# A change to a kernel

A Trainium2 kernel in raw Bass. Each change is traced through the code before it is run; then its result is given, and at the end why.

## The inputs

From the reference program:

~~~python
kernel_name = 'mk_flamingo_gated_d1_seqx_r2_9a6f6f'
~~~

The reference program's inputs, by name, type and shape:

~~~text
x: float32 [4, 1024, 1024]
ctx_1024: float32 [4, 1024, 512]
g_xattn: float32 [1]
g_ffn: float32 [1]
L0_xattn_in_proj_w: float32 [1024, 512]
L0_xattn_conv_w: float32 [1024, 1, 4]
L0_xattn_conv_b: float32 [1024]
L0_xattn_x_proj_w: float32 [64, 1024]
L0_xattn_dt_proj_w: float32 [1024, 32]
L0_xattn_dt_proj_b: float32 [1024]
L0_xattn_A_log: float32 [1024, 16]
L0_xattn_D: float32 [1024]
L0_ffn_router_w: float32 [1024, 16]
L0_ffn_router_b: float32 [16]
L0_ffn_expert_w: float32 [1024, 1024]
L0_ffn_expert_b: float32 [1024]
~~~

## The kernel

This version passes the check below. Parts that the changes do not touch are left out, as marked.

~~~python
from contextlib import ExitStack
import numpy as np
import concourse.bass as bass
from concourse import mybir
ALU = mybir.AluOpType
ACT = mybir.ActivationFunctionType
AX = mybir.AxisListType
F32 = mybir.dt.float32
U32 = mybir.dt.uint32
P = 128
B, L, D = 4, 1024, 1024
DM = 512
KC = DM // P
E = D // P
NS = 16
R = 32
TAPS = 4
HB = 2
T = L // HB
TT = T // P
NC = B * HB
NX = 16
TOPK = B * L // NX
EPS = 1e-5
GN = 2
GQ = NS // GN
G = E * GQ
NST = 4
BITS = 30
HALO = TAPS - 1
IN_SLOT = [s - G for s in (1, 4, 8, 11, 14, 18, 21, 25)]
XIN_SLOT = [s + 7 for s in IN_SLOT]
CONV_SLOT = [s + 8 for s in IN_SLOT]
SILU_SLOT, XP_SLOT, LOW_SLOT = [37 - G], [s - G for s in (38, 39, 40, 41)], [47 - G]
DTP_SLOT = [GQ * e - 16 for e in range(E)]
SP_SLOT = [GQ * e - 9 for e in range(E)]
REST_SLOT = [s + 1 for s in SP_SLOT]
DT_SLOT = [s + 2 for s in SP_SLOT]
DIAG_SLOT = [GQ * e + 4 for e in range(E)]
SKIP_SLOT = [GQ * e + 7 for e in range(E)]
SZ_SLOT = [9, 41]
Y_SLOT = [s + 4 for s in SKIP_SLOT]
YT_SLOT = [17, 22] + [s + 1 for s in Y_SLOT[2:]]
RES_SLOT = [s + 7 for s in YT_SLOT]
LN2_SLOT = [80 + 14 * t for t in range(TT)]
RS_SLOT = [s + 1 for s in LN2_SLOT]
XF_SLOT = [s + 6 for s in LN2_SLOT]
XFP_SLOT = [s + 7 * f + 1 for s in XF_SLOT for f in range(2)]
XFT_SLOT = [s + 6 for s in XFP_SLOT]
LG_SLOT = [s + 1 for s in XFT_SLOT]
SMI_SLOT, EXP_SLOT, SMO_SLOT = [LG_SLOT[-1] + 4], [LG_SLOT[-1] + 9], [LG_SLOT[-1] + 10]
def at(slots, g, began):
    return [(i, s // G) for i, s in enumerate(slots) if s % G == g and s // G <= began]
def n(b, o, K, k):
    return b * (HB * K) + (o * K + k)
def wait(eng, sem, value):
    if not (isinstance(value, int) and value <= 0):
        eng.wait_ge(sem, value)
def mamba_moe(nc, x, ctxT, g_xattn, g_ffn, winT, conv_w, conv_b, xpT, dtpT, dt_b, a_log, dvec,
              router_w, router_b, expert_w, expert_b, consts, row_masks, out):
    with ExitStack() as ctx:
        def sb(name, shape, dt=F32):
            return ctx.enter_context(nc.sbuf_tensor(name, shape, dt))
        def bank(name):
            return ctx.enter_context(nc.psum_tensor(name, [P, 512], F32))
        def sem(name):
            return ctx.enter_context(nc.semaphore(name))
        bc_dram = nc.dram_tensor("bc_scratch", [NC + 1, 2 * NS, T], F32, kind="Internal").ap()
        x2_dram = nc.dram_tensor("x2_scratch", [NC, P, TT, D], F32, kind="Internal").ap()
        xfT_dram = nc.dram_tensor("xfT_scratch", [NC, TT, P, E * P], F32, kind="Internal").ap()
# ... lines 71 to 88 left out
        mhalf = sb("mhalf", [P, B, E])
        ctx_sb = sb("ctx_sb", [P, KC, T])
        xt = sb("xt", [P, TT, D])
        sz = sb("sz", [P, E // 2, T])
        xin = [sb(f"xin{i}", [P, HALO + T]) for i in range(2)]
        halo = sb("halo", [P, E, HALO])
        u = [sb(f"u{i}", [P, E, T]) for i in range(2)]
        sp3 = sb("sp3", [P, 3, T])
        dt = [sb(f"dt{i}", [P, T]) for i in range(2)]
        dtu = [sb(f"dtu{i}", [P, T]) for i in range(2)]
        y = sb("y", [P, T])
        xpr = sb("xpr", [2 * R, T])
        bbc = sb("bbc", [P, NS, T])
        cbc = sb("cbc", [P, NS, T])
        decay = [sb(f"decay{i}", [P, GN, T]) for i in range(NST)]
        states = [sb(f"states{i}", [P, GN, T]) for i in range(NST)]
        carry = sb("carry", [P, E, NS])
        xr = [sb(f"xr{i}", [P, D]) for i in range(2)]
        xfT = sb("xfT", [P, E // 2, P])
        stats = [sb(f"stats{i}", [P, TT, 2, 6]) for i in range(2)]
        mv1 = sb("mv1", [P, B, E, 2])
        ve1 = sb("ve1", [P, B, E])
        ln1 = sb("ln1", [P, B, 2, E])
        cur = sb("cur", [P, 2, E])
        mv2 = sb("mv2", [P, TT, 2])
# ... lines 114 to 116 left out
        nb2 = sb("nb2", [P, TT])
        lg = sb("lg", [P, TT, NX])
        mx = sb("mx", [P, TT])
        sm = sb("sm", [P, TT])
        rc = sb("rc", [P, TT])
        S_tok = sb("S_tok", [P, TT, NC, NX])
        small = sb("small", [P, 16])
        bits = sb("bits", [P, 4], U32)
        coef = sb("coef", [P, TT, NC])
        pA = [bank("pA0"), bank("pA1")]
        pD = bank("pD")
        pY = [bank("pY0"), bank("pY1")]
        pT = bank("pT")
        pF = bank("pF")
        pL = bank("pL")
        s_w = sem("weights_in")
        s_c = sem("constants_ready")
        s_ctx = sem("context_in")
        s_dtp = [sem("dtp0_in"), sem("dtp1_in")]
        s_win = [sem("win0_in"), sem("win1_in")]
        s_x = sem("x_in")
        s_bcw = sem("bc_written")
        s_bcq = [sem(f"bc{q}_in") for q in range(GQ)]
        s_x2w = sem("x2_written")
        s_xfw = sem("xfT_written")
# ... lines 142 to 154 left out
        s_sp = sem("softplus_pieces")
# ... lines 156 to 178 left out
        s_pc = sem("dt_chain")
        s_dt = sem("dt_ready")
        s_hc = sem("states_times_c")
        s_x2 = sem("x2_ready")
        s_srt = sem("scores_turned")
        s_b = sem("search_step")
        s_cnt = sem("counts_summed")
        s_sel = sem("selection_step")
        s_sp2 = sem("selection_sums")
        s_mask = sem("masks_in")
        s_big = sem("expert_matrix_in")
        s_lx = [sem(f"xfT_in{t}") for t in range(TT)]
        s_l2 = [sem(f"x2_in{t}") for t in range(TT)]
        s_mm = sem("expert_product")
        s_o1 = sem("product_biased")
        s_o = sem("tile_done")
        s_out = [sem(f"out{t}_written") for t in range(TT)]
        block = ctx.enter_context(nc.Block())
        NW = 11
        EXP_LN = "natural_log_exp_and_others"
        def state_of(o, g):
            return states[g % NST]
        stage = [t[:].rearrange("p s t -> p (s t)") for t in decay]
        x_rows = x.rearrange("(b h) t d -> b (h t) d", h=HB)
        def eT(e):
            return slice(e * P, (e + 1) * P)
        ebias = cbc[:, 0:2, :].rearrange("p a t -> p (a t)")
        masks = cbc[:, 2, 0:2 * P + NC]
        same_expert = masks[:, 0:P]
        earlier = masks[:, P:2 * P]
        seg_of = masks[:, 2 * P:2 * P + NC]
        lt = [sz[:, 2 * i:2 * i + 2, :].rearrange("p a t -> p (a t)") for i in range(2)] + [xr[0][:], xr[1][:]]
        x2t = [xt[:, t, :] for t in range(TT)]
        ot = [u[1][:, 2 * t:2 * t + 2, :].rearrange("p a t -> p (a t)") for t in range(TT)]
        pC = [(pA[0], pA[1]), (pY[0], pY[1]), (pT, pF), (pD, pL)]
        wexp = bbc[:].rearrange("p (k a) t -> p k (a t)", k=E)
        srt = decay[0][:, 0, :]
        junk = decay[0][:, 1, :]
        gtm = decay[1][:, 0, :]
        eqm = decay[1][:, 1, :]
        cum = states[0][:, 0, :]
        sele = states[0][:, 1, :]
        ones = states[1][:, 0, :]
        @block.sync
        def _(sp):
            def w(dst, src):
                sp.dma_start(dst, src).then_inc(s_w, 16)
            def load_ctx(b, o):
                wait(sp, s_in, n(b, o, E, 0))
                sp.dma_start(ctx_sb[:], ctxT[b * HB + o]).then_inc(s_ctx, 16)
            def load_win(b, o, j):
                wait(sp, s_in, n(b, o, E, j - 1))
                sp.dma_start(win[j % 2][:], winT[j]).then_inc(s_win[j % 2], 16)
            def store_x2(b, o):
                wait(sp, s_x2, n(b, o, E, E))
                sp.dma_start(x2_dram[b * HB + o], xt[:]).then_inc(s_x2w, 16)
            def load_dtp(b, o, e):
                wait(sp, s_dtm, n(b, o, E, e - 1))
                sp.dma_start(dtp[e % 2][:], dtpT[e]).then_inc(s_dtp[e % 2], 16)
            def load_gate(b, o, part):
                wait(sp, s_y, n(b, o, E, part * (E // 2)))
                h = o % HB
                src = x_rows[b + o // HB].rearrange("(e p) d -> p e d", p=P)[
                    :, part * (E // 2):(part + 1) * (E // 2), h * T:(h + 1) * T]
                sp.dma_start(sz[:], src).then_inc(s_zx, 16)
            def load_stage(j):
                wait(sp, s_ln1, 2 * (j - 1) + 1)
                for t in range(TT):
                    k = j * TT + t
                    sp.dma_start(stage[t], x_rows[k // E, (k % E) * P:(k % E + 1) * P, :]).then_inc(s_stage[t], 16)
            def load_x(b, o):
                wait(sp, s_x2w, n(b, o, 16, 0))
                sp.dma_start(xt[:], x[b * HB + o].rearrange("(t p) d -> p t d", p=P)).then_inc(s_x, 16)
            def load_xr(b, o, t):
                wait(sp, s_xfp, n(b, o, 2 * TT, 2 * (t - 1)))
                sp.dma_start(xr[t % 2][:], x2_dram[b * HB + o, :, t, :]).then_inc(s_xr[t % 2], 16)
            def store_xfT(b, o, f):
                wait(sp, s_xfT, n(b, o, 2 * TT, f + 1))
                half_of = slice((f % 2) * 512, (f % 2 + 1) * 512)
                sp.dma_start(xfT_dram[b * HB + o, f // 2, :, half_of], xfT[:].rearrange("p k t -> p (k t)")).then_inc(s_xfw, 16)
            def store_bc(b, o):
                wait(sp, s_low, n(b, o, 1, 1))
                sp.dma_start(bc_dram[b * HB + o], xpr[R:2 * R, :]).then_inc(s_bcw, 16)
                wait(sp, s_bcw, n(b, o, 16, 16))
            def load_bc(b, o, q):
                wait(sp, s_hc, n(b, o - 1, G, (E - 1) * GQ + q + 1))
                for k, dst in ((0, bbc), (NS, cbc)):
                    src = bc_dram[b * HB + o, k + GN * q:k + GN * (q + 1), :].rearrange("s t -> (s t)")
                    src = src.rearrange("(a f) -> a f", a=1).broadcast_to([P, GN * T])
                    sp.dma_start(dst[:, GN * q:GN * (q + 1), :].rearrange("p s t -> p (s t)"), src) \
                        .then_inc(s_bcq[q], 16)
            WIN_SLOT = [IN_SLOT[j] - G + 1 for j in (E - 2, E - 1)] + [IN_SLOT[j] + 1 for j in range(E - 2)]
            GATE_SLOT = [s - 6 for s in SZ_SLOT]
            ST_SLOT = [9 + G]
            LX_SLOT = [9]
            XR_SLOT = [9 + G] * 2 + [XFP_SLOT[1] + 1, XFP_SLOT[3] + 1]
            XFW_SLOT = [s + 1 for s in XFT_SLOT]
            CTX_SLOT = [IN_SLOT[-1] - G + 1]
            BC_SLOT = [LOW_SLOT[0] + 1]
            DTW_SLOT = [DTP_SLOT[e] - 15 for e in range(E)]
            BCQ_SLOT = [q - GQ for q in range(GQ)]
# ... lines 280 to 300 left out
            def half(b, o, began):
                for g in range(G):
                    side(b, o, g, began)
# ... lines 304 to 323 left out
            load_dtp(0, 0, 2)
            load_dtp(0, 0, 3)
            for q in range(GQ):
                load_bc(0, 0, q)
            for h in range(HB):
                half(0, h, h)
            with sp.Fori(1, B) as b:
                for h in range(HB):
                    half(b, h, 2)
            for h in range(HB):
                for g in range(G):
                    for i, k in at(ST_SLOT, g, 2):
                        if k > h:
                            store_x2(B, h - k)
                            sp.wait_ge(s_x2w, n(B, 0, 16, 0))
                    for i, k in at(XR_SLOT, g, 2):
                        if k > h:
                            load_xr(B, h - k, i)
                    for i, k in at(XFW_SLOT, g, 2):
                        if k > h:
                            store_xfT(B, h - k, i)
            for q in range(GQ):
                sp.wait_ge(s_bcq[q], n(B, 0, 32, 32))
            sp.dma_start(wexp, expert_w.rearrange("(k p) f -> p k f", p=P)).then_inc(s_big, 16)
            sp.dma_start(ebias, expert_b.rearrange("(a f) -> a f", a=1).broadcast_to([P, D])).then_inc(s_big, 16)
            sp.dma_start(masks, row_masks).then_inc(s_mask, 16)
            sp.wait_ge(s_x2w, n(B, 0, 16, 0))
            sp.wait_ge(s_xfw, n(B, 0, 16 * 2 * TT, 0))
            sp.wait_ge(s_xfp, n(B, 0, 2 * TT, 0))
            sp.wait_ge(s_y, n(B, 0, E, 0))
            def load_tile(c, t, k):
                wait(sp, s_mm, k - (TT - 1))
                sp.dma_start(lt[t], xfT_dram[c, t]).then_inc(s_lx[t], 16)
                wait(sp, s_o, k - (TT - 1))
                sp.dma_start(x2t[t], x2_dram[c, :, t, :]).then_inc(s_l2[t], 16)
            def store_tile(c, t, k):
                sp.wait_ge(s_o, k + 1)
                sp.dma_start(out[c, t * P:(t + 1) * P, :], ot[t]).then_inc(s_out[t], 16)
            for t in range(TT):
                load_tile(0, t, t)
            with sp.Fori(1, NC) as c:
                for t in range(TT):
                    store_tile(c - 1, t, (c - 1) * TT + t)
# ... lines 367 to 369 left out
            for t in range(TT):
                sp.wait_ge(s_out[t], 16 * NC)
        @block.tensor
        def _(pe):
            def inproj(b, o, j, part):
                ks = range(part * (KC // 2), (part + 1) * (KC // 2))
                if part == 0:
                    inproj_waits(b, o, j)
                for k in ks:
                    mm = pe.matmul(pA[j % 2][:], win[j % 2][:, k, :], ctx_sb[:, k, :], start=(k == 0), stop=(k == KC - 1))
                if part == 1:
                    mm.then_inc(s_in, 1)
            def inproj_waits(b, o, j):
                wait(pe, s_ctx, n(b, o, 16, 16))
                wait(pe, s_win[j % 2], n(b, o, 16 * E // 2, 16 * (j // 2 + 1)))
                wait(pe, s_xin, n(b, o, E, j - 1))
                if j == 0:
                    wait(pe, s_low, n(b, o, 1, 0))
            def xproj(b, o, part):
                if part == 0:
                    wait(pe, s_u, n(b, o, 1, 1))
                    wait(pe, s_xin, n(b, o, E, E))
                for e in range(part * 2, part * 2 + 2):
                    mm = pe.matmul(pA[0][0:2 * R, :], xp[:, e, :], u[o % 2][:, e, :], start=(e == 0), stop=(e == E - 1))
                if part == 3:
                    mm.then_inc(s_xp, 1)
            def dtproj(b, o, e):
                wait(pe, s_low, n(b, o, 1, 1))
                wait(pe, s_dtp[e % 2], n(b, o, 16 * E // 2, 16 * (e // 2 + 1)))
                wait(pe, s_sp, n(b, o, E, e))
                pe.matmul(pD[:], dtp[e % 2][:], xpr[0:R, :], start=True, stop=True).then_inc(s_dtm, 1)
            def sum_states(b, o, g):
                e = g // GQ
                wait(pe, s_hc, n(b, o, G, g + 1))
                if g % GQ == 0:
                    wait(pe, s_y, n(b, o, E, e - 1))
                for i in range(GN):
                    mm = pe.matmul(pY[e % 2][:], ident, state_of(o, g)[:, i, :],
                                   start=(g % GQ == 0 and i == 0), stop=False)
                mm.then_inc(s_ns, 1)
            def add_skip(b, o, e):
                wait(pe, s_diag, n(b, o, E, e + 1))
                pe.matmul(pY[e % 2][:], ddiag[e % 2][:], u[o % 2][:, e, :], start=False, stop=True).then_inc(s_skip, 1)
            def turn_y(b, o, e):
                wait(pe, s_y, n(b, o, E, e + 1))
                wait(pe, s_x2, n(b, o, E, e))
                if e == 0:
                    wait(pe, s_x, n(b, o, 16, 16))
                pe.matmul(pT[:].rearrange("p (t d) -> p t d", t=TT), ident, xt[:, :, eT(e)], start=True, stop=False)
                for t in range(TT):
                    mm = pe.matmul(pT[:, eT(t)], y[:, eT(t)], tgid[:], start=False, stop=(t == TT - 1))
                mm.then_inc(s_yT, 1)
            def turn_xf(b, o, f):
                t = f // 2
                wait(pe, s_xf, n(b, o, TT, t + 1))
                wait(pe, s_xfT, n(b, o, 2 * TT, f))
                for k in range(4):
                    mm = pe.transpose(pF[:, eT(k)], xr[t % 2][:, eT(4 * (f % 2) + k)], ident)
                mm.then_inc(s_xfp, 1)
            def logits(b, o, f):
                t = f // 2
                wait(pe, s_xfT, n(b, o, 2 * TT, f + 1))
                if f == 0:
                    wait(pe, s_sm, n(b, o - 1, 6, 1))
                for k in range(4):
                    mm = pe.matmul(pL[:, t * NX:(t + 1) * NX], xfT[:, k, :], rw[:, 4 * (f % 2) + k, :],
                                   start=(f % 2 == 0 and k == 0), stop=(f % 2 == 1 and k == 3))
                mm.then_inc(s_lgm, 1)
            def side(b, o, g, began):
                for e, k in at(SKIP_SLOT, g, began):
                    add_skip(b, o - k, e)
                for j, k in at(IN_SLOT, g, began):
                    inproj(b, o - k, j, 0)
                for j, k in at([s + 1 for s in IN_SLOT], g, began):
                    inproj(b, o - k, j, 1)
                for i, k in at(XP_SLOT, g, began):
                    xproj(b, o - k, i)
                for e, k in at(DTP_SLOT, g, began):
                    dtproj(b, o - k, e)
                late(b, o, g, began)
            def late(b, o, g, began, least=0):
                for e, k in at(YT_SLOT, g, began):
                    if k >= least:
                        turn_y(b, o - k, e)
                for f, k in at(XFP_SLOT, g, began):
                    if k >= least:
                        turn_xf(b, o - k, f)
                for t, k in at(LG_SLOT, g, began):
                    if k >= least:
                        logits(b, o - k, t)
            def half(b, o, began):
                for g in range(G):
                    sum_states(b, o, g)
                    side(b, o, g, began)
# ... lines 464 to 472 left out
            for h in range(HB):
                half(0, h, h)
            with pe.Fori(1, B) as b:
                for h in range(HB):
                    half(b, h, 2)
            for h in range(HB):
                for g in range(G):
                    late(B, h, g, 2, h + 1)
            pe.wait_ge(s_sm, n(B, 0, 6, 0))
            pe.wait_ge(s_mask, 16)
            for j in range(TT):
                mm = pe.transpose(pF[:, eT(j)], S_tok[:, j, :, :].rearrange("p c s -> p (c s)"), ident)
            mm.then_inc(s_srt, 1)
            with pe.Fori(0, BITS) as i:
                pe.wait_ge(s_b, i * 4 + (2 + 2))
                pe.matmul(pD[:, 0:1], same_expert, small[:, 0:1], start=True, stop=True).then_inc(s_cnt, 1)
            pe.wait_ge(s_sel, 3)
            pe.matmul(pD[:, 2:3], same_expert, small[:, 1:2], start=True, stop=True)
            pe.matmul(pD[:, 4:5], earlier, cum[:, T - 1:T], start=True, stop=True).then_inc(s_sp2, 1)
            pe.wait_ge(s_sel, 8)
            for j in range(TT):
                mm = pe.matmul(pL[:, j * NC:(j + 1) * NC], sele[:, eT(j)], seg_of, start=True, stop=True)
            mm.then_inc(s_sp2, 1)
            pe.wait_ge(s_big, 32)
            def product(t, k, cc):
                pe.wait_ge(s_lx[t], (cc + 1) * 16)
                wait(pe, s_o1, k - (TT - 1))
                for hh in range(2):
                    for kk in range(E):
                        mm = pe.matmul(pC[t][hh][:], lt[t][:, eT(kk)], wexp[:, kk, hh * 512:(hh + 1) * 512],
                                       start=(kk == 0), stop=(kk == E - 1))
                mm.then_inc(s_mm, 1)
            pe.wait_ge(s_sel, 9)
            for t in range(TT):
                product(t, t, 0)
            with pe.Fori(1, NC) as c:
                for t in range(TT):
                    product(t, c * TT + t, c)
        @block.scalar
        def _(act):
            def xin_ready(b, o, j):
                wait(act, s_in, n(b, o, E, j + 1))
                wait(act, s_cv, n(b, o, HALO * E, HALO * (j - 1)))
                if j == 0:
                    wait(act, s_skip, n(b, o - 2, E, E))
                first = o % HB == 0
                nc.scalar.copy(xin[j % 2][:, 0:HALO], zero3[:] if first else halo[:, j, :])
                nc.scalar.copy(xin[j % 2][:, HALO:], pA[j % 2][:])
                if first:
                    nc.scalar.copy(halo[:, j, :], pA[j % 2][:, T - HALO:T])
                nc.scalar.activation(u[o % 2][:, j, :], pA[j % 2][:], ACT.Identity, bias=cb[:, j:j + 1],
                                     scale=cw[:, j, HALO:HALO + 1]).then_inc(s_xin, 1)
            def silu_u(b, o):
                wait(act, s_cv, n(b, o, HALO * E, HALO * E))
                uu = u[o % 2][:].rearrange("p e t -> p (e t)")
                nc.scalar.activation(uu, uu, ACT.Silu).then_inc(s_u, 1)
                nc.scalar.preload_act_table_set(EXP_LN)
            def low(b, o):
                wait(act, s_xp, n(b, o, 1, 1))
                wait(act, s_dtm, n(b, o, E, 0))
                wait(act, s_bcw, n(b, o, 16, 0))
                nc.scalar.copy(xpr[:], pA[0][0:2 * R, :]).then_inc(s_low, 1)
            def softplus(b, o, e):
                k = n(b, o, 2 * E, 2 * e)
                wait(act, s_dtm, n(b, o, E, e + 1))
                wait(act, s_dt, n(b, o, E, e))
                bias = dtb[:, e:e + 1]
                nc.scalar.activation(sp3[:, 0, :], pD[:], ACT.Abs, bias=bias).then_inc(s_spa, 1)
                act.wait_ge(s_spa, k + 1)
                nc.scalar.activation(sp3[:, 0, :], sp3[:, 0, :], ACT.Exp, scale=-1.0).then_inc(s_spa, 1)
                act.wait_ge(s_spa, k + 2)
                nc.scalar.activation(sp3[:, 1, :], sp3[:, 0, :], ACT.Identity, bias=1.0)
                nc.scalar.activation(sp3[:, 2, :], sp3[:, 0, :], ACT.Ln, bias=1.0)
                nc.scalar.activation(dt[e % 2][:], pD[:], ACT.Relu, bias=bias).then_inc(s_sp, 1)
            def decays(b, o, g):
                e, q = divmod(g, GQ)
                if q == 0:
                    wait(act, s_dt, n(b, o, E, e + 1))
                wait(act, s_scan, n(b, o, G, g - (NST - 1)))
                for i in range(GN):
                    s = e * NS + q * GN + i
                    a = nc.scalar.activation(decay[g % NST][:, i, :], dt[e % 2][:], ACT.Exp, scale=an[:, s:s + 1])
                a.then_inc(s_dec, 1)
            def diagonal(b, o, e):
                wait(act, s_skip, n(b, o, E, e - 1))
                nc.scalar.activation(ddiag[e % 2][:], ident, ACT.Copy, scale=dv[:, e:e + 1]).then_inc(s_diag, 1)
            def residual(b, o, e):
                wait(act, s_yT, n(b, o, E, e + 1))
                nc.scalar.copy(xt[:, :, eT(e)], pT[:].rearrange("p (t d) -> p t d", t=TT)).then_inc(s_x2, 1)
            def norm_x2(b, o, t):
                wait(act, s_rs2, n(b, o, TT, t + 1))
                nc.scalar.activation(xr[t % 2][:], xr[t % 2][:], ACT.Identity, bias=nb2[:, t:t + 1],
                                     scale=rs2[:, t:t + 1]).then_inc(s_xf, 1)
            def xfT_out(b, o, f):
                t = f // 2
                wait(act, s_xfp, n(b, o, 2 * TT, f + 1))
                wait(act, s_lgm, n(b, o, 2 * TT, f))
                wait(act, s_xfw, n(b, o, 16 * 2 * TT, 16 * f))
                nc.scalar.copy(xfT[:].rearrange("p k t -> p (k t)"), pF[:]) \
                    .then_inc(s_xfT, 1)
            def gate_silu(b, o, part):
                if part == 0:
                    wait(act, s_cur, n(b, o, 1, 1))
                wait(act, s_zx, n(b, o, 32, 16 * (part + 1)))
                for i in range(E // 2):
                    e = part * (E // 2) + i
                    nc.scalar.activation(sz[:, i, :], sz[:, i, :], ACT.Silu, bias=cur[:, 1, e:e + 1],
                                         scale=cur[:, 0, e:e + 1]).then_inc(s_sz, 1)
                nc.scalar.preload_act_table_set(EXP_LN)
            def router_exp(b, o):
                wait(act, s_sm, n(b, o, 6, 3))
                nc.scalar.activation(lg[:], lg[:], ACT.Exp).then_inc(s_ex, 1)
            def late(b, o, g, began, least=0):
                for e, k in at(RES_SLOT, g, began):
                    if k >= least:
                        residual(b, o - k, e)
                for f, k in at(XFT_SLOT, g, began):
                    if k >= least:
                        xfT_out(b, o - k, f)
                for t, k in at(XF_SLOT, g, began):
                    if k >= least:
                        norm_x2(b, o - k, t)
                for _, k in at(EXP_SLOT, g, began):
                    if k >= least:
                        router_exp(b, o - k)
            def half(b, o, began):
                for g in range(G):
                    decays(b, o, g)
                    for e, k in at(DIAG_SLOT, g, began):
                        diagonal(b, o - k, e)
                    for j, k in at(XIN_SLOT, g, began):
                        xin_ready(b, o - k, j)
                    for _, k in at(SILU_SLOT, g, began):
                        silu_u(b, o - k)
                    for _, k in at(LOW_SLOT, g, began):
                        low(b, o - k)
                    for e, k in at(SP_SLOT, g, began):
                        softplus(b, o - k, e)
                    for part, k in at(SZ_SLOT, g, began):
                        gate_silu(b, o - k, part)
                    late(b, o, g, began)
            act.wait_ge(s_w, 16 * NW)
            nc.scalar.activation(al[:], al[:], ACT.Exp).then_inc(s_c, 1)
            nc.scalar.activation(tg[:], gg[:], ACT.Tanh).then_inc(s_c, 1)
            nc.scalar.preload_act_table_set(EXP_LN)
            act.wait_ge(s_c, 6)
            for j in range(E):
                xin_ready(0, 0, j)
            silu_u(0, 0)
            low(0, 0)
            softplus(0, 0, 0)
            softplus(0, 0, 1)
            for h in range(HB):
                half(0, h, h)
            with act.Fori(1, B) as b:
                for h in range(HB):
                    half(b, h, 2)
            for h in range(HB):
                for g in range(G):
                    late(B, h, g, 2, h + 1)
        @block.vector
        def _(dve):
            def conv(b, o, j):
                wait(dve, s_xin, n(b, o, E, j + 1))
                for i in range(HALO):
                    k = n(b, o, HALO * E, HALO * j + i)
                    if i:
                        dve.wait_ge(s_cv, k)
                    nc.vector.scalar_tensor_tensor(out=u[o % 2][:, j, :], in0=xin[j % 2][:, i:i + T],
                                                   scalar=cw[:, j, i:i + 1], in1=u[o % 2][:, j, :],
                                                   op0=ALU.mult, op1=ALU.add).then_inc(s_cv, 1)
            def log1p_rest(b, o, e):
                wait(dve, s_sp, n(b, o, E, e + 1))
                nc.vector.scalar_tensor_tensor(out=sp3[:, 1, :], in0=sp3[:, 1, :], scalar=-1.0, in1=sp3[:, 0, :],
                                               op0=ALU.add, op1=ALU.subtract).then_inc(s_e1, 1)
            def input_of(b, o, g, i):
                e, q = divmod(g, GQ)
                if i == 0:
                    if q == 0:
                        wait(dve, s_dt, n(b, o, E, e + 1))
                    if e == 0:
                        wait(dve, s_bcq[q], n(b, o, 32, 32))
                    wait(dve, s_ns, n(b, o, G, g - (NST - 1)))
                nc.vector.tensor_tensor(state_of(o, g)[:, i, :], dtu[e % 2][:], bbc[:, GN * q + i, :], ALU.mult) \
                    .then_inc(s_dbu, 1)
            def keep_carry(b, o, g):
                e, q = divmod(g, GQ)
                dve.wait_ge(s_scan, n(b, o, G, g + 1))
                nc.vector.tensor_copy(carry[:, e, q * GN:(q + 1) * GN], state_of(o, g)[:, :, T - 1]).then_inc(s_carry, 1)
            def group(b, o, g):
                e, q = divmod(g, GQ)
# ... lines 664 to 671 left out
                for i in range(GN):
                    dve.wait_ge(s_dbu, n(b, o, GN * G, GN * g + i + 1))
                    if i == 0:
                        wait(dve, s_dec, n(b, o, G, g + 1))
# ... lines 676 to 680 left out
            def y_out(b, o, e):
                wait(dve, s_skip, n(b, o, E, e + 1))
                wait(dve, s_sz, n(b, o, E, e + 1))
                wait(dve, s_yT, n(b, o, E, e))
                nc.vector.tensor_tensor(y[:], pY[e % 2][:], sz[:, e % (E // 2), :], ALU.mult).then_inc(s_y, 1)
# ... lines 686 to 698 left out
            def row_ln1(b, o):
                wait(dve, s_sz, n(b, o, E, 0))
                nc.vector.tensor_scalar(cur[:], ln1[:, b, :, :], 1.0, None, ALU.mult).then_inc(s_cur, 1)
# ... lines 702 to 713 left out
            def softmax_in(b, o):
                wait(dve, s_lgm, n(b, o, 2 * TT, 2 * TT))
                nc.vector.tensor_tensor(lg[:], pL[:, 0:TT * NX].rearrange("p (t s) -> p t s", t=TT), rb[:], ALU.add) \
                    .then_inc(s_sm, 1)
                dve.wait_ge(s_sm, n(b, o, 6, 1))
                nc.vector.tensor_reduce(mx[:], lg[:], AX.X, ALU.max).then_inc(s_sm, 1)
                dve.wait_ge(s_sm, n(b, o, 6, 2))
                nc.vector.tensor_tensor(lg[:], lg[:], mx[:].rearrange("p (t a) -> p t a", a=1).broadcast_to([P, TT, NX]),
                                        ALU.subtract).then_inc(s_sm, 1)
            def softmax_out(b, o):
                wait(dve, s_ex, n(b, o, 1, 1))
                nc.vector.tensor_reduce(sm[:], lg[:], AX.X, ALU.add).then_inc(s_sm, 1)
                dve.wait_ge(s_sm, n(b, o, 6, 4))
                nc.vector.reciprocal(rc[:], sm[:]).then_inc(s_sm, 1)
                dve.wait_ge(s_sm, n(b, o, 6, 5))
                nc.vector.tensor_tensor(S_tok[:, :, b * HB + o, :], lg[:],
                                        rc[:].rearrange("p (t a) -> p t a", a=1).broadcast_to([P, TT, NX]),
                                        ALU.mult).then_inc(s_sm, 1)
            def late(b, o, g, began, least=0):
                for e, k in at(Y_SLOT, g, began):
                    if k >= least:
                        y_out(b, o - k, e)
                for t, k in at(LN2_SLOT, g, began):
                    if k >= least:
                        ln2_stats(b, o - k, t)
                for _, k in at(SMI_SLOT, g, began):
                    if k >= least:
                        softmax_in(b, o - k)
                for _, k in at(SMO_SLOT, g, began):
                    if k >= least:
                        softmax_out(b, o - k)
            def half(b, o, began):
                for g in range(G):
                    group(b, o, g)
                    for j, k in at(CONV_SLOT, g, began):
                        conv(b, o - k, j)
                    for e, k in at(REST_SLOT, g, began):
                        log1p_rest(b, o - k, e)
                    late(b, o, g, began)
                    if g == 4:
                        row_ln1(b, o)
# ... lines 755 to 766 left out
            dve.wait_ge(s_rs1, 1)
            nc.vector.scalar_tensor_tensor(out=ln1[:, :, 1, :], in0=mv1[:, :, :, 0], scalar=-1.0, in1=ln1[:, :, 0, :],
                                           op0=ALU.mult, op1=ALU.mult).then_inc(s_ln1b, 1)
            dve.wait_ge(s_ln1b, 2)
            for h in range(HB):
                half(0, h, h)
            with dve.Fori(1, B) as b:
                for h in range(HB):
                    half(b, h, 2)
            for h in range(HB):
                for g in range(G):
                    late(B, h, g, 2, h + 1)
            thr, bit, cand, step = (bits[:, i:i + 1] for i in range(4))
            dve.wait_ge(s_srt, 1)
            dve.wait_ge(s_ns, n(B, 0, G, 0))
            nc.vector.tensor_copy(srt, pF[:]).then_inc(s_b, 1)
            nc.vector.memset(thr, 0)
            nc.vector.memset(ones, 1.0)
            nc.vector.memset(bit, 1 << (BITS - 1)).then_inc(s_b, 1)
            with dve.Fori(0, BITS) as i:
                dve.wait_ge(s_b, i * 4 + 2)
                nc.vector.tensor_tensor(cand, thr, bit, ALU.bitwise_or).then_inc(s_b, 1)
                dve.wait_ge(s_b, i * 4 + 3)
                nc.vector.tensor_scalar(junk, srt, cand.bitcast(F32), 0.0, ALU.is_ge, ALU.add,
                                        accum_out=small[:, 0:1]).then_inc(s_b, 1)
# ... lines 792 to 796 left out
                nc.vector.tensor_tensor(thr, thr, step, ALU.bitwise_or).then_inc(s_b, 1)
            dve.wait_ge(s_b, BITS * 4 + 2)
            thf = thr.bitcast(F32)
            nc.vector.tensor_scalar(gtm, srt, thf, 0.0, ALU.is_gt, ALU.add, accum_out=small[:, 1:2])
# ... lines 801 to 805 left out
            dve.wait_ge(s_sel, 4)
            nc.vector.tensor_tensor(small[:, 4:5], small[:, 3:4], pD[:, 4:5], ALU.subtract).then_inc(s_sel, 1)
            dve.wait_ge(s_sel, 5)
            nc.vector.scalar_tensor_tensor(out=sele, in0=cum, scalar=small[:, 4:5], in1=eqm,
                                           op0=ALU.is_le, op1=ALU.mult).then_inc(s_sel, 1)
            dve.wait_ge(s_sel, 6)
            nc.vector.tensor_tensor(sele, sele, gtm, ALU.add).then_inc(s_sel, 1)
            dve.wait_ge(s_sel, 7)
            nc.vector.tensor_tensor(sele, sele, srt, ALU.mult).then_inc(s_sel, 1)
            dve.wait_ge(s_sp2, 2)
            nc.vector.tensor_scalar(coef[:], pL[:, 0:TT * NC].rearrange("p (t c) -> p t c", t=TT), tg[:, 1:2], None,
                                    ALU.mult).then_inc(s_sel, 1)
            dve.wait_ge(s_sel, 9)
            dve.wait_ge(s_big, 32)
            def finish(t, k, cc):
                dve.wait_ge(s_mm, k + 1)
                wait(dve, s_out[t], cc * 16)
                for hh in range(2):
                    z = nc.vector.tensor_tensor(ot[t][:, hh * 512:(hh + 1) * 512], pC[t][hh][:],
                                                ebias[:, hh * 512:(hh + 1) * 512], ALU.add)
                z.then_inc(s_o1, 1)
                dve.wait_ge(s_o1, k + 1)
                dve.wait_ge(s_l2[t], (cc + 1) * 16)
                nc.vector.scalar_tensor_tensor(out=ot[t], in0=ot[t], scalar=coef[:, t, cc:cc + 1] if isinstance(cc, int)
                                               else coef[:, t, bass.ds(cc, 1)], in1=x2t[t],
                                               op0=ALU.mult, op1=ALU.add).then_inc(s_o, 1)
            for t in range(TT):
                finish(t, t, 0)
            with dve.Fori(1, NC) as c:
                for t in range(TT):
                    finish(t, c * TT + t, c)
        @block.gpsimd
        def _(pool):
            def dt_block(b, o, e):
                k = n(b, o, 2 * E, 2 * e)
                wait(pool, s_e1, n(b, o, E, e + 1))
                nc.gpsimd.tensor_tensor(sp3[:, 2, :], sp3[:, 2, :], sp3[:, 1, :], ALU.subtract).then_inc(s_pc, 1)
                pool.wait_ge(s_pc, k + 1)
                nc.gpsimd.tensor_tensor(dt[e % 2][:], dt[e % 2][:], sp3[:, 2, :], ALU.add).then_inc(s_pc, 1)
                pool.wait_ge(s_pc, k + 2)
                wait(pool, s_dbu, n(b, o, GN * G, GN * GQ * (e - 1)))
                nc.gpsimd.tensor_tensor(dtu[e % 2][:], dt[e % 2][:], u[o % 2][:, e, :], ALU.mult).then_inc(s_dt, 1)
            def times_c(b, o, g):
                e, q = divmod(g, GQ)
                if e == 0:
                    wait(pool, s_bcq[q], n(b, o, 32, 32))
                if o % HB == 0:
                    wait(pool, s_carry, b * G + (g + 1))
                else:
                    wait(pool, s_scan, n(b, o, G, g + 1))
                st = state_of(o, g)
                nc.gpsimd.tensor_tensor(st[:], st[:], cbc[:, GN * q:GN * (q + 1), :], ALU.mult).then_inc(s_hc, 1)
            def rstd2(b, o, t):
                wait(pool, s_bn, n(b, o, 3 * TT, 3 * t + 3))
                nc.gpsimd.tensor_tensor(rs2[:, t:t + 1], ve2[:, t:t + 1], mhalf[:, 0, 0:1], ALU.pow).then_inc(s_pr, 1)
                pool.wait_ge(s_pr, n(b, o, TT, t + 1))
                nc.gpsimd.tensor_tensor(nb2[:, t:t + 1], nm2[:, t:t + 1], rs2[:, t:t + 1], ALU.mult).then_inc(s_rs2, 1)
            def late(b, o, g, began, least=0):
                for t, k in at(RS_SLOT, g, began):
                    if k >= least:
                        rstd2(b, o - k, t)
            def half(b, o, began):
                for g in range(G):
                    times_c(b, o, g)
                    for e, k in at(DT_SLOT, g, began):
                        dt_block(b, o - k, e)
                    late(b, o, g, began)
            pool.wait_ge(s_c, 5)
            pool.wait_ge(s_ln1b, 1)
            nc.gpsimd.tensor_tensor(ln1[:, :, 0, :], ve1[:], mhalf[:], ALU.pow).then_inc(s_rs1, 1)
            dt_block(0, 0, 0)
            for h in range(HB):
                half(0, h, h)
            with pool.Fori(1, B) as b:
                for h in range(HB):
                    half(b, h, 2)
            for h in range(HB):
                for g in range(G):
                    late(B, h, g, 2, h + 1)
def _row_masks():
    seg, ex = np.arange(P) // NX, np.arange(P) % NX
    same = ex[:, None] == ex[None, :]
    early = same & (seg[:, None] < seg[None, :])
    of = seg[:, None] == np.arange(NC)[None, :]
    return np.concatenate([same, early, of], axis=1).astype(np.float32)
def by_block(w):
    return np.moveaxis(w.reshape(E, P, *w.shape[1:]), 0, 1)
def kernel(**inputs):
    import concourse.bacc as _bacc
    from concourse.bass_utils import run_bass_kernel_spmd as _run
    a = {k: np.asarray(v) for k, v in inputs.items()}
    ctx = a["ctx_1024"].reshape(NC, T, KC, P).transpose(0, 3, 2, 1)
    arrays = {
        "x": a["x"].reshape(NC, T, D),
# ... lines 900 to 919 left out
    args = [nc.dram_tensor(f"in_{k}", v.shape, mybir.dt.from_np(v.dtype), kind="ExternalInput").ap()
            for k, v in arrays.items()]
    o = nc.dram_tensor("out", (NC, T, D), F32, kind="ExternalOutput").ap()
# ... lines 923 to 926 left out
~~~

## The check

Each version is built for the chip and then run in the instruction-level simulator with its race detector on. The run must end, and the outputs must be finite and agree with the reference within bounds. A version can fail by a data race, a semaphore race, a deadlock, NaN or inf, wrong values, a read of memory that it has not written, or a refusal by the build. The simulator fills memory that was never written with NaN and refuses most reads of bytes that still belong to an earlier tile.

## Change 1, to the kernel above

~~~diff
--- before.py
+++ after.py
@@ -7,6 +7,7 @@
 AX = mybir.AxisListType
 F32 = mybir.dt.float32
 U32 = mybir.dt.uint32
+F32R = mybir.dt.float32r
 P = 128
 B, L, D = 4, 1024, 1024
 DM = 512
@@ -28,6 +29,7 @@
 NST = 4
 BITS = 30
 HALO = TAPS - 1
+LOW_BITS = 12
 IN_SLOT = [s - G for s in (1, 4, 8, 11, 14, 18, 21, 25)]
 XIN_SLOT = [s + 7 for s in IN_SLOT]
 CONV_SLOT = [s + 8 for s in IN_SLOT]
@@ -98,10 +100,8 @@
         dtu = [sb(f"dtu{i}", [P, T]) for i in range(2)]
         y = sb("y", [P, T])
         xpr = sb("xpr", [2 * R, T])
-        bbc = sb("bbc", [P, NS, T])
-        cbc = sb("cbc", [P, NS, T])
-        decay = [sb(f"decay{i}", [P, GN, T]) for i in range(NST)]
-        states = [sb(f"states{i}", [P, GN, T]) for i in range(NST)]
+        decay = [sb(f"decay{i}", [P, GN, T]) for i in range(2)]
+        states = [sb(f"states{i}", [P, GN, T]) for i in range(2)]
         carry = sb("carry", [P, E, NS])
         xr = [sb(f"xr{i}", [P, D]) for i in range(2)]
         xfT = sb("xfT", [P, E // 2, P])
@@ -123,6 +123,17 @@
         small = sb("small", [P, 16])
         bits = sb("bits", [P, 4], U32)
         coef = sb("coef", [P, TT, NC])
+        with ExitStack() as scan:
+            def scan_sb(name, shape):
+                return scan.enter_context(nc.sbuf_tensor(name, shape, F32))
+            bbc = scan_sb("bbc", [P, NS, T])
+            cbc = scan_sb("cbc", [P, NS, T])
+            decay += [scan_sb(f"decay{i}", [P, GN, T]) for i in range(2, NST)]
+            states += [scan_sb(f"states{i}", [P, GN, T]) for i in range(2, NST)]
+        whi = sb("whi", [P, E, D], F32R)
+        wlo = sb("wlo", [P, E, D], F32R)
+        thi = [sb(f"thi{i}", [P, D], F32R) for i in range(2)]
+        tlo = [sb(f"tlo{i}", [P, D], F32R) for i in range(2)]
         pA = [bank("pA0"), bank("pA1")]
         pD = bank("pD")
         pY = [bank("pY0"), bank("pY1")]
@@ -186,7 +197,11 @@
         s_sel = sem("selection_step")
         s_sp2 = sem("selection_sums")
         s_mask = sem("masks_in")
-        s_big = sem("expert_matrix_in")
+        s_big = sem("expert_bias_in")
+        s_wr = [sem(f"expert_rows{i}_in") for i in range(4)]
+        s_cut = sem("cut")
+        s_hi = sem("high_half")
+        s_lo = sem("low_half")
         s_lx = [sem(f"xfT_in{t}") for t in range(TT)]
         s_l2 = [sem(f"x2_in{t}") for t in range(TT)]
         s_mm = sem("expert_product")
@@ -202,16 +217,17 @@
         x_rows = x.rearrange("(b h) t d -> b (h t) d", h=HB)
         def eT(e):
             return slice(e * P, (e + 1) * P)
-        ebias = cbc[:, 0:2, :].rearrange("p a t -> p (a t)")
-        masks = cbc[:, 2, 0:2 * P + NC]
+        wraw = [u[0][:, 2 * i:2 * i + 2, :].rearrange("p a t -> p (a t)") for i in range(4)]
+        ebias = sp3[:, 0:2, :].rearrange("p a t -> p (a t)")
+        masks = sp3[:, 2, 0:2 * P + NC]
         same_expert = masks[:, 0:P]
         earlier = masks[:, P:2 * P]
         seg_of = masks[:, 2 * P:2 * P + NC]
+        cut = [ctx_sb[:, 2 * i:2 * i + 2, :].rearrange("p a t -> p (a t)") for i in range(2)]
         lt = [sz[:, 2 * i:2 * i + 2, :].rearrange("p a t -> p (a t)") for i in range(2)] + [xr[0][:], xr[1][:]]
         x2t = [xt[:, t, :] for t in range(TT)]
         ot = [u[1][:, 2 * t:2 * t + 2, :].rearrange("p a t -> p (a t)") for t in range(TT)]
         pC = [(pA[0], pA[1]), (pY[0], pY[1]), (pT, pF), (pD, pL)]
-        wexp = bbc[:].rearrange("p (k a) t -> p k (a t)", k=E)
         srt = decay[0][:, 0, :]
         junk = decay[0][:, 1, :]
         gtm = decay[1][:, 0, :]
@@ -330,29 +346,33 @@
             with sp.Fori(1, B) as b:
                 for h in range(HB):
                     half(b, h, 2)
-            for h in range(HB):
-                for g in range(G):
-                    for i, k in at(ST_SLOT, g, 2):
-                        if k > h:
-                            store_x2(B, h - k)
-                            sp.wait_ge(s_x2w, n(B, 0, 16, 0))
-                    for i, k in at(XR_SLOT, g, 2):
-                        if k > h:
-                            load_xr(B, h - k, i)
-                    for i, k in at(XFW_SLOT, g, 2):
-                        if k > h:
-                            store_xfT(B, h - k, i)
+            def load_w(k):
+                wait(sp, s_lo, k - 3)
+                sp.dma_start(wraw[k % 4], expert_w[k * P:(k + 1) * P, :]).then_inc(s_wr[k % 4], 16)
+            store_x2(B, -1)
+            sp.wait_ge(s_x2w, n(B, 0, 16, 0))
+            load_xr(B, -1, 0)
+            load_xr(B, -1, 1)
+            sp.wait_ge(s_dt, n(B, 0, E, 1))
+            sp.wait_ge(s_sp, n(B, 0, E, 2))
             for q in range(GQ):
                 sp.wait_ge(s_bcq[q], n(B, 0, 32, 32))
-            sp.dma_start(wexp, expert_w.rearrange("(k p) f -> p k f", p=P)).then_inc(s_big, 16)
+            for k in range(4):
+                load_w(k)
+            for t in range(TT):
+                store_xfT(B, -1, 2 * t)
+                store_xfT(B, -1, 2 * t + 1)
+                if t < TT - 2:
+                    load_xr(B, -1, t + 2)
+                    load_w(2 * t + 4)
+                    load_w(2 * t + 5)
             sp.dma_start(ebias, expert_b.rearrange("(a f) -> a f", a=1).broadcast_to([P, D])).then_inc(s_big, 16)
             sp.dma_start(masks, row_masks).then_inc(s_mask, 16)
-            sp.wait_ge(s_x2w, n(B, 0, 16, 0))
             sp.wait_ge(s_xfw, n(B, 0, 16 * 2 * TT, 0))
             sp.wait_ge(s_xfp, n(B, 0, 2 * TT, 0))
             sp.wait_ge(s_y, n(B, 0, E, 0))
             def load_tile(c, t, k):
-                wait(sp, s_mm, k - (TT - 1))
+                wait(sp, s_lo, k + (E - (TT - 1)) if not isinstance(c, int) or c else 0)
                 sp.dma_start(lt[t], xfT_dram[c, t]).then_inc(s_lx[t], 16)
                 wait(sp, s_o, k - (TT - 1))
                 sp.dma_start(x2t[t], x2_dram[c, :, t, :]).then_inc(s_l2[t], 16)
@@ -483,9 +503,26 @@
             for j in range(TT):
                 mm = pe.transpose(pF[:, eT(j)], S_tok[:, j, :, :].rearrange("p c s -> p (c s)"), ident)
             mm.then_inc(s_srt, 1)
-            with pe.Fori(0, BITS) as i:
+            def product_rows(t, k, kk):
+                if kk == 0:
+                    pe.wait_ge(s_hi, k + (E + 1))
+                    pe.wait_ge(s_lo, k + (E + 1))
+                    wait(pe, s_o1, k - (TT - 1))
+                hi, lo = thi[t % 2], tlo[t % 2]
+                for x_part, w_part in ((hi, whi), (hi, wlo), (lo, whi)):
+                    for hh in range(2):
+                        mm = pe.matmul(pC[t][hh][:], x_part[:, eT(kk)],
+                                       w_part[:, kk, hh * 512:(hh + 1) * 512],
+                                       start=(kk == 0 and x_part is hi and w_part is whi),
+                                       stop=(kk == E - 1 and x_part is lo))
+                if kk == E - 1:
+                    mm.then_inc(s_mm, 1)
+            for i in range(BITS):
+                t, r = divmod(i, BITS // 3)
                 pe.wait_ge(s_b, i * 4 + (2 + 2))
                 pe.matmul(pD[:, 0:1], same_expert, small[:, 0:1], start=True, stop=True).then_inc(s_cnt, 1)
+                if r < E:
+                    product_rows(t, t, r)
             pe.wait_ge(s_sel, 3)
             pe.matmul(pD[:, 2:3], same_expert, small[:, 1:2], start=True, stop=True)
             pe.matmul(pD[:, 4:5], earlier, cum[:, T - 1:T], start=True, stop=True).then_inc(s_sp2, 1)
@@ -493,21 +530,13 @@
             for j in range(TT):
                 mm = pe.matmul(pL[:, j * NC:(j + 1) * NC], sele[:, eT(j)], seg_of, start=True, stop=True)
             mm.then_inc(s_sp2, 1)
-            pe.wait_ge(s_big, 32)
-            def product(t, k, cc):
-                pe.wait_ge(s_lx[t], (cc + 1) * 16)
-                wait(pe, s_o1, k - (TT - 1))
-                for hh in range(2):
-                    for kk in range(E):
-                        mm = pe.matmul(pC[t][hh][:], lt[t][:, eT(kk)], wexp[:, kk, hh * 512:(hh + 1) * 512],
-                                       start=(kk == 0), stop=(kk == E - 1))
-                mm.then_inc(s_mm, 1)
             pe.wait_ge(s_sel, 9)
-            for t in range(TT):
-                product(t, t, 0)
+            for kk in range(E):
+                product_rows(TT - 1, TT - 1, kk)
             with pe.Fori(1, NC) as c:
                 for t in range(TT):
-                    product(t, c * TT + t, c)
+                    for kk in range(E):
+                        product_rows(t, c * TT + t, kk)
         @block.scalar
         def _(act):
             def xin_ready(b, o, j):
@@ -627,9 +656,25 @@
             with act.Fori(1, B) as b:
                 for h in range(HB):
                     half(b, h, 2)
+            def high_w(k):
+                act.wait_ge(s_cut, k + 1)
+                nc.scalar.copy(whi[:, k, :], cut[k % 2]).then_inc(s_hi, 1)
+            def high_tile(t, k):
+                act.wait_ge(s_cut, k + (E + 1))
+                wait(act, s_mm, k - 1)
+                nc.scalar.copy(thi[t % 2][:], cut[t % 2]).then_inc(s_hi, 1)
             for h in range(HB):
                 for g in range(G):
                     late(B, h, g, 2, h + 1)
+                    for t, k in at(XF_SLOT, g, 2):
+                        if k > h:
+                            high_w(2 * t)
+                            high_w(2 * t + 1)
+            for t in range(TT):
+                high_tile(t, t)
+            with act.Fori(1, NC) as c:
+                for t in range(TT):
+                    high_tile(t, c * TT + t)
         @block.vector
         def _(dve):
             def conv(b, o, j):
@@ -773,12 +818,33 @@
             with dve.Fori(1, B) as b:
                 for h in range(HB):
                     half(b, h, 2)
+            def high_bits(dst, src):
+                return nc.vector.tensor_scalar(dst.bitcast(U32), src.bitcast(U32), LOW_BITS, LOW_BITS,
+                                               ALU.logical_shift_right, ALU.logical_shift_left)
+            def cut_w(k):
+                dve.wait_ge(s_wr[k % 4], 16 * (k // 4 + 1))
+                if k == 0:
+                    dve.wait_ge(s_ctx, n(B, 1, 16, 16))
+                wait(dve, s_hi, k - 1)
+                wait(dve, s_lo, k - 1)
+                high_bits(cut[k % 2], wraw[k % 4]).then_inc(s_cut, 1)
+            def cut_tile(t, k, cc):
+                dve.wait_ge(s_lx[t], (cc + 1) * 16)
+                dve.wait_ge(s_hi, k + (E - 1))
+                dve.wait_ge(s_lo, k + (E - 1))
+                high_bits(cut[t % 2], lt[t]).then_inc(s_cut, 1)
             for h in range(HB):
                 for g in range(G):
                     late(B, h, g, 2, h + 1)
+                    for t, k in at(LN2_SLOT, g, 2):
+                        if k > h:
+                            cut_w(2 * t)
+                            cut_w(2 * t + 1)
             thr, bit, cand, step = (bits[:, i:i + 1] for i in range(4))
             dve.wait_ge(s_srt, 1)
             dve.wait_ge(s_ns, n(B, 0, G, 0))
+            for t in range(TT - 1):
+                cut_tile(t, t, 0)
             nc.vector.tensor_copy(srt, pF[:]).then_inc(s_b, 1)
             nc.vector.memset(thr, 0)
             nc.vector.memset(ones, 1.0)
@@ -816,7 +882,7 @@
             nc.vector.tensor_scalar(coef[:], pL[:, 0:TT * NC].rearrange("p (t c) -> p t c", t=TT), tg[:, 1:2], None,
                                     ALU.mult).then_inc(s_sel, 1)
             dve.wait_ge(s_sel, 9)
-            dve.wait_ge(s_big, 32)
+            dve.wait_ge(s_big, 16)
             def finish(t, k, cc):
                 dve.wait_ge(s_mm, k + 1)
                 wait(dve, s_out[t], cc * 16)
@@ -829,11 +895,17 @@
                 nc.vector.scalar_tensor_tensor(out=ot[t], in0=ot[t], scalar=coef[:, t, cc:cc + 1] if isinstance(cc, int)
                                                else coef[:, t, bass.ds(cc, 1)], in1=x2t[t],
                                                op0=ALU.mult, op1=ALU.add).then_inc(s_o, 1)
-            for t in range(TT):
-                finish(t, t, 0)
+            cut_tile(TT - 1, TT - 1, 0)
+            finish(0, 0, 0)
             with dve.Fori(1, NC) as c:
                 for t in range(TT):
-                    finish(t, c * TT + t, c)
+                    cut_tile(t, c * TT + t, c)
+                    if t < TT - 1:
+                        finish(t + 1, (c - 1) * TT + (t + 1), c - 1)
+                    else:
+                        finish(0, c * TT, c)
+            for t in range(1, TT):
+                finish(t, (NC - 1) * TT + t, NC - 1)
         @block.gpsimd
         def _(pool):
             def dt_block(b, o, e):
@@ -879,9 +951,25 @@
             with pool.Fori(1, B) as b:
                 for h in range(HB):
                     half(b, h, 2)
+            def low_w(k):
+                pool.wait_ge(s_cut, k + 1)
+                nc.gpsimd.tensor_tensor(wlo[:, k, :], wraw[k % 4], cut[k % 2], ALU.subtract).then_inc(s_lo, 1)
+            def low_tile(t, k):
+                pool.wait_ge(s_cut, k + (E + 1))
+                wait(pool, s_mm, k - 1)
+                nc.gpsimd.tensor_tensor(tlo[t % 2][:], lt[t], cut[t % 2], ALU.subtract).then_inc(s_lo, 1)
             for h in range(HB):
                 for g in range(G):
                     late(B, h, g, 2, h + 1)
+                    for t, k in at(RS_SLOT, g, 2):
+                        if k > h:
+                            low_w(2 * t)
+                            low_w(2 * t + 1)
+            for t in range(TT):
+                low_tile(t, t)
+            with pool.Fori(1, NC) as c:
+                for t in range(TT):
+                    low_tile(t, c * TT + t)
 def _row_masks():
     seg, ex = np.arange(P) // NX, np.arange(P) % NX
     same = ex[:, None] == ex[None, :]
~~~

### Trace

1. The hunks in order.
 - Constants: `F32R` and `LOW_BITS = 12` are added.
 - Allocation: `bbc`, `cbc`, `decay2..3` and `states2..3` move into a closed inner stack. `whi`, `wlo`, `thi`, `tlo` follow it.
 - Semaphores: `s_big` is renamed; `s_wr[4]`, `s_cut`, `s_hi`, `s_lo` are new.
 - Views: `wraw` on `u[0]`, `ebias` and `masks` on `sp3`, `cut` on `ctx_sb`; `wexp` goes.
 - Sync: the slot-driven epilogue becomes a hand-written list with `load_w`; `load_tile` waits on `s_lo`.
 - PE: `product_rows` in three partial products, interleaved with the unrolled search.
 - ACT: `high_w`, `high_tile`. DVE: `cut_w`, `cut_tile`, `finish` shifted. Pool: `low_w`, `low_tile`.

2. Space. Freed: 32768 + 32768 + 2·4096 + 2·4096 = 81920 bytes per partition. Added: `whi` 32768, `wlo` 32768, `thi` 8192, `tlo` 8192 = 81920. The total does not grow, and `whi` lies on `bbc`, `wlo` on `cbc`, `thi` on `decay2..3`, `tlo` on `states2..3`, if freed space is reused in order.

3. May `whi` be written while old `bbc` data is in flight? `load_bc` for segment 8 waits for the last `s_hc`, and Sync waits `s_bcq[q]` for `n(4,0,32,32)` = 288 before any `load_w`. Then `s_wr` leads to `cut_w`, `s_cut` and `high_w`. DVE's `input_of` reads were waited for through `s_dbu` in `group`. `wlo` follows the same chain. `tlo` on `states2..3` is written only after `cut_tile`, which stands behind `dve.wait_ge(s_ns, n(B, 0, G, 0))`. These overlays are ordered.

4. Is `wraw` on `u[0]` safe against segment 8's run-ahead? `IN_SLOT` is negative, so `u[0]` holds segment 8. Sync waits `s_dt` for 65 (`dt_block` of segment 8, e=0), whose chain passes `s_low` and `s_xp`, so `xproj` has read it. `DT_SLOT[1]` = 1 is not ahead. `s_sp` for 66 covers the last `sp3` write before `ebias` and `masks`. For `cut`, `s_ctx` for `n(4,1,16,16)` = 160 equals ten loads (`CTX_SLOT` = -102, two halves ahead; part of `side` is left out), and `load_ctx` waits on `s_in`. Closed.

5. New operands: `high_bits` shifts U32 views on DVE in SBUF, which raw-bit mode keeps exact; ACT and Pool write F32R into SBUF; matmuls take F32R on both sides. Integer immediates are used for the shifts. Nothing printed shows a refusal.

6. Now the order of the ACT epilogue. G = E·GQ = 8·8 = 64 and TT = 4. `LN2_SLOT` = 80, 94, 108, 122; `XF_SLOT` adds 6: 86, 100, 114, 128. `RS_SLOT` = 81, 95, 109, 123.
 `at(XF_SLOT, g, 2)` yields (0,1) at g=22, (1,1) at g=36, (2,1) at g=50, and for 128 it yields (3,2) at g=0.

7. Does `if k > h` select segment 7 alone? For k=1 it does: only h=0 qualifies. For (3,2) both h=0 (2 > 0) and h=1 (2 > 1) qualify. The late work itself needs both: `norm_x2(B, -2, 3)` for segment 6 and `norm_x2(B, -1, 3)` for segment 7. The new calls `high_w(2 * t)` and `high_w(2 * t + 1)` carry no segment, so ACT issues 6, 7 at h=0, g=0, then 0 to 5, then 6, 7 again at h=1. That is ten calls, not eight, with 6 first.

8. What does that first call wait for? `act.wait_ge(s_cut, k + 1)` with k=6 is `s_cut >= 7`. DVE issues `cut_w(0)`, `cut_w(1)` at g=16, then `cut_w(2)` at g=30, which has `wait(dve, s_hi, k - 1)` = `s_hi >= 1`. `s_hi` is raised only by ACT's `high_w` and `high_tile`, and ACT stands at `high_w(6)`. So `s_cut` can be at most 2, and 7 is out of reach.

9. The stop comes even sooner. `RES_SLOT` for e=6 is `SKIP_SLOT[6]` 55 + 4 + 1 + 7 = 67, and for e=7 it is 75: k=1, g=3 and g=11 of the epilogue, behind `high_w(6)` on the ACT queue. Sync's `store_x2(B, -1)` waits `s_x2` for `n(4,-1,8,8)` = 64, but it stays at 62. No `load_w` is issued, `s_wr[0]` stays 0, and DVE's `cut_w(0)` cannot run. The ring is ACT on DVE, DVE on Sync, Sync on ACT. ACT's queue is strict FIFO, as the Trainium skill's PSUM page states, so nothing behind the wait can overtake it.

10. Do the other two engines share the fault? `LN2_SLOT` ends at 122 and `RS_SLOT` at 123, both k=1, so `cut_w` and `low_w` run eight times each in order. Only ACT's slot list crosses 128.

11. The removed Sync loop. `XFP_SLOT` = 87, 94, 101, 108, 115, 122, 129, 136; `XFW_SLOT` = 94, 101, 108, 115, 122, 129, 136, 143. The last three have k=2, so the old loop at h=0 ran `store_xfT(B, -2, 5..7)` for segment 6. The new list has only `store_xfT(B, -1, ...)`. Three stores, 48 increments, are missing. `xfT_out(B, -2, 6)` waits `s_xfw` for 6·128 + 96 = 864, while five stores of segment 6 give 848; the next store, segment 7's f=0, waits `s_xfT` for 57, which needs that very `xfT_out`. This is a second stop, independent of the first, and the final `s_xfw` wait for 1024 would miss it too.

12. The remaining places. `load_w` waits `s_lo >= k - 3`, matching four `wraw` slots; `cut` reuse at `s_hi, s_lo >= k - 1` matches two slots; `product_rows` asks `k + 9`, which is eight weights plus k+1 tiles. These counts agree if each helper runs eight times, which ACT's does not.

13. Forecast: the overlays and counts hold, but ACT meets `high_w(6)` at epilogue g=0 before the residuals that feed the weight loads. The cycle exists on every schedule, ahead of any value being compared. A hang is expected, with a build refusal over an F32R operand as the smaller alternative.

Verdict before the run: it deadlocks (chance of passing: 3 in 100).

### Result

The version deadlocked.

~~~text
DeadlockException: Deadlock detected!
simulate(): machine quiescent with 46 timeline(s) still parked — deadlock:
  core 0 I-10198: parked on SemWait { wait: SyncWait { sync_type: semaphore, id: 119, ant_name: Some("x2_back0"), wait_mode: sem_ge_imm, wait_value: Some(240), wait_reg: None }, receive_overhead_ns: 7 }
  core 0 I-11739: parked on SemWait { wait: SyncWait { sync_type: semaphore, id: 156, ant_name: Some("ln2_steps"), wait_mode: sem_ge_imm, wait_value: Some(87), wait_reg: None }, receive_overhead_ns: 35 }
[cut]
~~~

## Trying a fix

Steps 6 to 9 and 11 found both stops. `x2_back0` at 240 (likely `ln2_stats`) and `ln2_steps` at 87 (`rstd2`) concern tile 0 of segment 7, unloaded behind `store_x2(B, -1)`. The repair selects segment 7 by `k == h + 1` and restores three stores. The message is cut.

~~~diff
--- before.py
+++ after.py
@@ -350,8 +350,11 @@
                 wait(sp, s_lo, k - 3)
                 sp.dma_start(wraw[k % 4], expert_w[k * P:(k + 1) * P, :]).then_inc(s_wr[k % 4], 16)
+            store_xfT(B, -2, 5)
+            store_xfT(B, -2, 6)
             store_x2(B, -1)
             sp.wait_ge(s_x2w, n(B, 0, 16, 0))
             load_xr(B, -1, 0)
             load_xr(B, -1, 1)
+            store_xfT(B, -2, 7)
             sp.wait_ge(s_dt, n(B, 0, E, 1))
             sp.wait_ge(s_sp, n(B, 0, E, 2))
@@ -668,5 +671,5 @@
                     late(B, h, g, 2, h + 1)
                     for t, k in at(XF_SLOT, g, 2):
-                        if k > h:
+                        if k == h + 1:
                             high_w(2 * t)
                             high_w(2 * t + 1)
~~~

ACT now issues `high_w` 0 to 7 once each, the last two at h=1. Stores 5 and 6 of segment 6 precede `store_x2`, because ACT's `xfT_out` of f=6 stands before the last residual; store 7 keeps its old place. `s_xfw` reaches 1024. Space is unchanged. What remains is what the hang hid: races on the overlays, the F32R operands, the accuracy of the split product, and left-out lines such as the tenth context load. Chance of passing: 80 in 100.

The patched version passed the check.

The pass confirms that the hang is gone and that the overlays, counts and F32R products meet the simulator's bounds; the patched version was not run on a chip. It cures the fault and gives up no part of the change. The hunks were not tested apart. The forecast's reason covers store 5 alone, since `xfT_out(B, -2, 6)` needs 864. DVE and Pool keep `if k > h:`, harmless while their slots stay below 128.

## Why change 1 failed

The rule comes from the code plus the strict FIFO stated on the Trainium skill's PSUM page: a wait whose increment lies behind it in a ring never ends. A chip would hang too (not run).

Before the change, the late calls carried `h - k`, so a pair admitted in both halves named two segments, and the Sync loop stored for both. The new calls carry no segment, and the hand-written list names one.

The trace in hindsight. The trace found the cause. Steps 6 to 9 decided it, and step 11 found the other stop, which the patched version removes with its three stores for segment 6. The park at the reload wait, just ahead of `cut_w(0)` in likely left-out code, agrees with step 9's result. Either stop alone would leave the two printed parks, since each keeps ACT from the last residual; the printed part of the message does not tell them apart. Step 2's placement "if freed space is reused in order" was a guess. The patched version, which keeps the operands and the allocation, settles the doubts of steps 3 to 5 for the simulator only; its pass does not show which buffer lies on which.

To carry over. When work is hung on an existing slot loop in a drain epilogue, list every (index, k) pair for each half, since with `began` 2 and two halves a slot from 2·G to 3·G - 1 passes `k > h` twice. When such a loop is replaced by a hand-written list, account for every call it made, those for the older segment included.
